# A change to a kernel

A Trainium2 kernel in raw Bass. Each change is traced through the code before it is run; then its result is given, and at the end why.

## The inputs

The reference program's inputs, by name, type and shape:

~~~text
x: float32 [32, 64, 512]
ctx_4096: float32 [32, 64, 512]
pos_BxS2: int32 [32, 64]
mask_BxSxS2_ik0: int32 [32, 64, 64]
L0_xattn_Wq: float32 [512, 4096]
L0_xattn_Wk: float32 [512, 1024]
L0_xattn_Wv: float32 [512, 1024]
L0_xattn_Wo: float32 [4096, 512]
L0_ffn_kernel: float32 [512, 512]
L0_ffn_bias: float32 [512]
~~~

## The kernel

This version passes the check below.

~~~python
from contextlib import ExitStack
import numpy as np
import concourse.bass as bass
from concourse import mybir
F32 = mybir.dt.float32
F32R = mybir.dt.float32r
BF16 = mybir.dt.bfloat16
FP16 = mybir.dt.float16
I32 = mybir.dt.int32
U32 = mybir.dt.uint32
U8 = mybir.dt.uint8
ALU = mybir.AluOpType
ACT = mybir.ActivationFunctionType
AX = mybir.AxisListType
HALVES = 2
GROUPS = 8
CHUNKS = 2
STEPS = HALVES * GROUPS * CHUNKS
PAIRS = 4 * STEPS
HALF = 8 * GROUPS
RAW = 4
WO_RING = 6
PROJ = 3
SCALE = float(1.0 / np.sqrt(np.float32(128.0)))
FIRST = -4
class Queue:
    def __init__(self, sem):
        self.sem, self.count, self.items = sem, 0, []
    def add(self, made, fn, *waits):
        self.items.append((fn, waits, made))
class Program:
    def __init__(self):
        self.at = {}
        self.prod = {}
    def done_by(self, queue, name):
        queue.count += 1
        assert name not in self.at, name
        self.at[name] = (queue.sem, queue.count)
    def issue(self, queue, eng):
        seen = {}
        for fn, waits, made in queue.items:
            for name in waits:
                if name is None:
                    continue
                sem, value = self.at[name]
                if seen.get(id(sem), 0) < value:
                    eng.wait_ge(sem, value)
                    seen[id(sem)] = value
            ins = fn(eng)
            if made is not None and ins is not None:
                ins.then_inc(queue.sem, 1)
def group_of(step):
    return (step // CHUNKS) % GROUPS
def build(nc, x, ctxT, pos, mask, wq, wk, wv, wo, fkT, fbias, table, eye, out):
    ctx = ExitStack()
    with ctx:
        def sb(name, shape, dt):
            return ctx.enter_context(nc.sbuf_tensor(name, shape, dt))
        def pb(name, shape):
            return ctx.enter_context(nc.psum_tensor(name, shape, F32))
        def sem(name):
            return ctx.enter_context(nc.semaphore(name))
        XH, XL = sb("XH", [128, 4, 1024], F32R), sb("XL", [128, 4, 1024], F32R)
        CH, CL = sb("CH", [128, 4, 1024], F32R), sb("CL", [128, 4, 1024], F32R)
        acc = sb("acc", [128, 8, 512], F32)
        COS, SIN = sb("COS", [128, 1024], F32), sb("SIN", [128, 1024], F32)
        qT = sb("qT", [128, 2, 8, 4, 64], F32)
        kT = sb("kT", [128, 2, 512], F32)
        VH, VL = sb("VH", [128, 8, 256], F32R), sb("VL", [128, 8, 256], F32R)
        QH, QL = sb("QH", [128, 4, 4, 128], F32R), sb("QL", [128, 4, 4, 128], F32R)
        KH, KL = sb("KH", [128, 4, 128], F32R), sb("KL", [128, 4, 128], F32R)
        UH, UL = sb("UH", [128, 4, 256], F32R), sb("UL", [128, 4, 256], F32R)
        OH, OL = sb("OH", [128, WO_RING, 512], F32R), sb("OL", [128, WO_RING, 512], F32R)
        raw = sb("raw", [128, RAW, 512], F32)
        AH, AL = sb("AH", [128, 2, 4, 128], F32R), sb("AL", [128, 2, 4, 128], F32R)
        t2 = sb("t2", [128, 512], F32)
        sm = sb("sm", [128, 2, 256], F32)
        PH, PL = sb("PH", [128, 256], F32R), sb("PL", [128, 256], F32R)
        ident = sb("ident", [128, 128], F32)
        mk = sb("mk", [128, 8, 128], U8)
        W4 = sb("W4", [128, 4, 512], BF16)
        bias = sb("bias", [128, 512], F32)
        FH, FL = sb("FH", [128, 4, 128], FP16), sb("FL", [128, 4, 128], FP16)
        tiny = sb("tiny", [128, 76], F32)
        st6, mv0, ve0, rs0 = tiny[:, 0:6], tiny[:, 6:8], tiny[:, 8:9], tiny[:, 9:10]
        mhalf, neg = tiny[:, 10:11], tiny[:, 11:12]
        nmx, rsum, rinv = tiny[:, 12:16], tiny[:, 16:20], tiny[:, 20:24]
        idx = tiny[:, 28:44]
        amax, pw = tiny[:, 44:60], tiny[:, 60:76]
        proj = pb("proj", [128, PROJ, 512])
        pS = pb("pS", [128, 512])
        pT = pb("pT", [128, 512])
        pV = pb("pV", [128, 2, 512])
        pO = pb("pO", [128, 512])
        P = Program()
        pe, act, dve, pool, sp = (Queue(sem("s_" + n)) for n in ("pe", "act", "dve", "pool", "sp"))
        names = {id(pe): "pe"}
        def add(queue, made, fn, *waits):
            if made is not None:
                P.done_by(queue, made)
            queue.add(made, fn, *waits)
        def dma(queue, name, dst, src, slot_sem, count, *waits):
            P.at[name] = (slot_sem, count)
            P.prod[(id(queue), len(queue.items))] = [name]
            queue.add(None, lambda e: (e.dma_start(dst, src).then_inc(slot_sem, 16), None)[1], *waits)
        s_eye, s_bias, s_pos = sem("s_eye"), sem("s_bias"), sem("s_pos")
        s_acc = [sem(f"s_acc{j}") for j in range(8)]
        s_out = [sem(f"s_out{j}") for j in range(8)]
        s_raw = [sem(f"s_raw{j}") for j in range(RAW)]
        s_cs = [sem(f"s_cs{j}") for j in range(8)]
        dma(sp, "POS", idx.bitcast(I32), pos, s_pos, 16)
        dma(sp, "X0", acc[:, 0, :], x[0], s_acc[0], 16)
        dma(sp, "EYE", ident[:, :], eye, s_eye, 16)
        for j in range(1, 4):
            dma(sp, f"X{j}", acc[:, j, :], x[j], s_acc[j], 16)
        add(dve, "MHALF", lambda e: e.memset(mhalf, -0.5))
        add(dve, "NEG", lambda e: e.memset(neg, -1.0e9))
        pf, pn = amax, pw
        add(dve, "IX1", lambda e: e.tensor_copy(pf, idx.bitcast(I32)), "POS")
        add(dve, "IX2", lambda e: e.tensor_scalar(pn, pf, 0.0, 512.0, ALU.is_lt, ALU.mult), "IX1")
        add(dve, "IX3", lambda e: e.tensor_tensor(pf, pf, pn, ALU.add), "IX2")
        add(dve, "IX4", lambda e: e.tensor_scalar(pn, pf, 0.0, 511.0, ALU.max, ALU.min), "IX3")
        add(dve, "IDX", lambda e: e.tensor_copy(idx.bitcast(U32), pn), "IX4")
        ring = {"n": 0, "free": [None] * RAW, "sem": [0] * RAW, "gather": [0] * 8}
        def hold(result=None):
            place = ring["n"] % RAW
            ring["n"] += 1
            free = ring["free"][place]
            assert free != "taken", "the ring comes round before the place is released"
            ring["free"][place] = result or "taken"
            return place, free
        def take(name, loads, result=None):
            place, free = hold(result)
            for i, (dst, src) in enumerate(loads(raw[:, place, :])):
                ring["sem"][place] += 16
                dma(sp, f"{name}.{i}" if i + 1 < len(loads(raw[:, place, :])) else name, dst, src,
                    s_raw[place], ring["sem"][place], free)
            return place
        def release(place, result):
            ring["free"][place] = result
        banks = {"n": 0, "free": [None] * PROJ}
        def bank():
            b = banks["n"] % PROJ
            banks["n"] += 1
            return b, banks["free"][b]
        def bank_free(b, result):
            banks["free"][b] = result
        t2_free = {"by": None}
        def split(name, hi, lo, src, view, free):
            place = take(name + ".raw", lambda r: [(view(r), src)])
            r = view(raw[:, place, :])
            add(act, name + ".hi", lambda e: e.copy(hi, r), name + ".raw", *free)
            add(pool, name, lambda e: e.tensor_tensor(lo, r, hi.bitcast(F32), ALU.subtract), name + ".hi")
            release(place, name)
        k4 = lambda r: r.rearrange("p (k d) -> p k d", k=4)
        def w_q(G, h):
            g = G % GROUPS
            split(f"WQ{G}.{h}", QH[:, h], QL[:, h], wq[4 * g + h], k4, [f"QP{4 * (2 * G - 1) + h}"] if G else [])
        def w_k(G):
            split(f"WK{G}", KH[:, :, :], KL[:, :, :], wk[G % GROUPS], k4, [f"KP{2 * G - 1}"] if G else [])
        def w_v(G):
            E = G - G % 2
            c = slice(128 * (G % 2), 128 * (G % 2) + 128)
            split(f"WV{G}", UH[:, :, c], UL[:, :, c], wv[G % GROUPS], k4, [f"VP{2 * E - 3}.3"] if E else [])
        def w_o(G, h):
            J = 4 * G + h
            r = J % WO_RING
            free = [f"OP{8 * ((J - WO_RING) // 4) + 7}"] if J >= WO_RING else []
            split(f"WO{G}.{h}", OH[:, r], OL[:, r], wo[4 * (G % GROUPS) + h], lambda v: v, free)
        def c_tile(s, t):
            T = 8 * (s // 16) + 4 * (s % 2) + t
            c = slice(512 * (s % 2) + 128 * t, 512 * (s % 2) + 128 * t + 128)
            free = [f"KP{s - 2}", f"VP{s - 4}.3"] if s >= 16 else []
            split(f"C{s}.{t}", CH[:, :, c], CL[:, :, c], ctxT[T], k4, free)
        def place_of(tag):
            if tag in ("LN0", "LN1", "LN2", "LN3"):
                T = int(tag[2:])
                return amax[:, 2 * T:2 * T + 2], amax[:, 8 + T:9 + T], amax[:, 12 + T:13 + T]
            return mv0, ve0, rs0
        def statistics(tag, src, factor, *waits):
            mv, ve, rs = place_of(tag)
            add(dve, tag + ".st", lambda e: e.bn_stats(st6, src), *waits)
            add(dve, tag + ".mv", lambda e: e.bn_aggr(mv, st6), tag + ".st")
            add(dve, tag + ".ve", lambda e: e.tensor_scalar(ve, mv[:, 1:2], 1e-5, 1.0 / factor ** 2, ALU.add, ALU.mult),
                tag + ".mv")
            add(pool, tag + ".rs", lambda e: e.tensor_tensor(rs, ve, mhalf, ALU.pow), tag + ".ve", "MHALF")
        def normalise(tag, dst, src, free):
            mv, ve, rs = place_of(tag)
            add(dve, tag + ".xn", lambda e: e.tensor_scalar(dst, src, mv[:, 0:1], rs, ALU.subtract, ALU.mult),
                tag + ".rs", free)
        def turn(tag, src, n, made_by):
            b, free = bank()
            def go(e):
                for k in range(n):
                    i = e.transpose(proj[:, b, 128 * k:128 * k + 128], src[:, 128 * k:128 * k + 128], ident[:, :])
                return i
            add(pe, tag, go, made_by, free, "EYE")
            return b, proj[:, b, 0:128 * n].rearrange("p (k t) -> p k t", k=n)
        def x_tile(s, t):
            j = 4 * (s % 2) + t
            T = 8 * (s // 16) + j
            if s < 16:
                src, here = acc[:, j, :], f"X{T}"
                place, free = hold(f"XT{T}")
            else:
                place, free = take(f"XR{T}", lambda r: [(r, x[T])], f"XT{T}"), None
                src, here = raw[:, place, :], f"XR{T}"
            dst = raw[:, place, :]
            statistics(f"LN{T}", src, 1.0, here)
            yield
            normalise(f"LN{T}", dst, src, free)
            yield
            b, v = turn(f"XT{T}", dst, 4, f"LN{T}.xn")
            c = slice(128 * j, 128 * j + 128)
            free = [f"QP{4 * (s - 2) + 3}"] if s >= 16 else []
            add(act, f"XH{T}", lambda e: e.copy(XH[:, :, c], v), f"XT{T}", *free)
            add(dve, f"XL{T}", lambda e: e.tensor_tensor(XL[:, :, c], v, XH[:, :, c].bitcast(F32), ALU.subtract),
                f"XH{T}")
            bank_free(b, f"XL{T}")
            yield
        def gather(T):
            if T < 8:
                place, free = T % RAW, None
                dst = qT[:, 1].rearrange("p a h t -> p (a h t)")[:, 256 * T:256 * T + 256]
            else:
                place, free = hold(f"CT{T}")
                dst = raw[:, place, 0:256]
            ring["gather"][T % 8] += 16
            s_g = s_cs[T % 8]
            P.at[f"CS{T}"] = (s_g, ring["gather"][T % 8])
            P.prod[(id(pool), len(pool.items))] = [f"CS{T}"]
            pool.add(None, lambda e: (e.indirect_dma_start(
                out=dst, out_offset=None, in_=table,
                in_offset=bass.IndirectOffsetOnAxis(ap=idx[:, T:T + 1].bitcast(U32), axis=0)
            ).then_inc(s_g, 16), None)[1], free, "IDX")
            gathered[T] = place, dst
        gathered = {}
        def rope_tile(s, t):
            j = 4 * (s % 2) + t
            T = 8 * (s // 16) + j
            place, src = gathered[T]
            b, v = turn(f"CT{T}", src, 2, f"CS{T}")
            c = slice(128 * j, 128 * j + 128)
            free = [f"QR{4 * (s - 2) + 3}.t", f"KR{s - 2}.t"] if s >= 16 else []
            add(act, f"COS{T}", lambda e: e.copy(COS[:, c], v[:, 0, :]), f"CT{T}", *free)
            add(act, f"SIN{T}", lambda e: e.copy(SIN[:, c], v[:, 1, :]), f"CT{T}")
            bank_free(b, f"SIN{T}")
        def mask_pair(half, j):
            m = HALF * half + j
            p = 8 * half + j
            place = take(f"MR{m}", lambda r: [
                (r[64 * i:64 * i + 64, 0:128].rearrange("q (b k) -> q b k", b=2).bitcast(I32),
                 mask[2 * p:2 * p + 2].rearrange("b q k -> q b k")) for i in range(2)])
            free = [f"SM{m - 8}"] if half else []
            add(dve, f"MK{m}", lambda e: e.tensor_scalar(mk[:, j, :], raw[:, place, 0:128].bitcast(I32), 0.0, None,
                                                         ALU.is_equal), f"MR{m}", *free)
            release(place, f"MK{m}")
        def three(e, dst, left, right, first=True, last=True):
            n = len(left)
            for k in range(n):
                (lh, ll), (rh, rl) = left[k], right[k]
                e.matmul(dst, lh, rh, start=first and k == 0, stop=False)
                e.matmul(dst, lh, rl, start=False, stop=False)
                i = e.matmul(dst, ll, rh, start=False, stop=last and k == n - 1)
            return i
        def rotate(tag, b, dst, j0, free):
            c = slice(512 * j0, 512 * j0 + 512)
            src = proj[:, b, :]
            add(dve, tag + ".c", lambda e: e.tensor_tensor(
                dst, src.rearrange("p (a t) -> p a t", t=64), COS[:, c].rearrange("p (a t) -> p a t", t=64), ALU.mult),
                *free)
            add(dve, None, lambda e: e.tensor_tensor(t2[0:64, :], src[64:128], SIN[64:128, c], ALU.mult),
                t2_free["by"])
            add(dve, tag + ".t", lambda e: e.tensor_tensor(t2[64:128, :], src[0:64], SIN[0:64, c], ALU.mult))
            bank_free(b, tag + ".t")
            add(pool, tag, lambda e: e.tensor_tensor(
                dst, dst, t2[:, :].rearrange("p (a t) -> p a t", t=64), ALU.add), tag + ".c", tag + ".t")
            t2_free["by"] = tag
        def tiles(s):
            return [8 * (s // 16) + 4 * (s % 2) + t for t in range(4)]
        def project_q(n):
            s, h = n // 4, n % 4
            G = s // 2
            b, free = bank()
            c = slice(512 * (s % 2), 512 * (s % 2) + 512)
            waits = [f"WQ{G}.{h}", free] + ([f"XL{T}" for T in tiles(s)] if h == 0 and s % 16 < 2 else [])
            add(pe, f"QP{n}", lambda e: three(e, proj[:, b, :], [(QH[:, h, k], QL[:, h, k]) for k in range(4)],
                                              [(XH[:, k, c], XL[:, k, c]) for k in range(4)]), *waits)
            need = [f"QP{n}"] + ([f"QK{4 * (s - 2) + 3}"] if s >= 2 else [])
            need += [f"SIN{T}" for T in tiles(s)] if h == 0 and s % 16 < 2 else []
            need += ["CT7"] if s == 1 else []
            rotate(f"QR{n}", b, qT[:, s % 2, :, h, :], s % 2, need)
        def project_k(s):
            G = s // 2
            b, free = bank()
            c = slice(512 * (s % 2), 512 * (s % 2) + 512)
            waits = [f"WK{G}", free] + ([f"C{s}.{t}" for t in range(4)] if s % 16 < 2 else [])
            add(pe, f"KP{s}", lambda e: three(e, proj[:, b, :], [(KH[:, k], KL[:, k]) for k in range(4)],
                                              [(CH[:, k, c], CL[:, k, c]) for k in range(4)]), *waits)
            need = [f"KP{s}"] + ([f"QK{4 * (s - 2) + 3}"] if s >= 2 else [])
            rotate(f"KR{s}", b, kT[:, s % 2, :].rearrange("p (a t) -> p a t", t=64), s % 2, need)
        def project_v(s, t):
            G = s // 2
            b, free = bank()
            j = 4 * (s % 2) + t
            c = slice(128 * j, 128 * j + 128)
            waits = [f"WV{G}", f"WV{G + 1}", f"C{s - s % 16 + s % 2}.{t}", free]
            add(pe, f"VP{s}.{t}", lambda e: three(e, proj[:, b, 0:256], [(CH[:, k, c], CL[:, k, c]) for k in range(4)],
                                                  [(UH[:, k, :], UL[:, k, :]) for k in range(4)]), *waits)
            add(act, f"VH{s}.{t}", lambda e: e.copy(VH[:, j, :], proj[:, b, 0:256]), f"VP{s}.{t}",
                *([f"PV{4 * (s - 2) + t}"] if s >= 2 else []))
            add(dve, f"VL{s}.{t}", lambda e: e.tensor_tensor(VL[:, j, :], proj[:, b, 0:256],
                                                             VH[:, j, :].bitcast(F32), ALU.subtract), f"VH{s}.{t}")
            bank_free(b, f"VL{s}.{t}")
        def scores(m):
            s, p = m // 4, m % 4
            def go(e):
                for hp in range(2):
                    for b in range(2):
                        i = e.matmul(pS[:, 128 * hp + 64 * b:128 * hp + 64 * b + 64],
                                     qT[:, s % 2, 2 * p + b, 2 * hp:2 * hp + 2, :].rearrange("p h t -> p (h t)"),
                                     kT[:, s % 2, 128 * p + 64 * b:128 * p + 64 * b + 64], start=True, stop=True)
                return i
            add(pe, f"QK{m}", go, f"QR{4 * s + 3}", f"KR{s}", f"SC{m - 1}" if m else None)
            v = sm[:, m % 2, :]
            add(act, f"SC{m}", lambda e: e.mul(v, pS[:, 0:256], SCALE), f"QK{m}", f"PT{m - 2}" if m >= 2 else None)
        def soft_max(m):
            v = sm[:, m % 2, :]
            v4 = v.rearrange("p (a k) -> p a k", a=4)
            j = m % 8
            add(dve, f"SM{m}", lambda e: e.copy_predicated(
                v.rearrange("p (h k) -> p h k", h=2), mk[:, j:j + 1, :].broadcast_to([128, 2, 128]),
                neg.unsqueeze(2).broadcast_to([128, 2, 128])), f"SC{m}", "NEG", f"MK{m - m % HALF + j}")
            add(dve, f"MX{m}", lambda e: e.tensor_reduce(nmx, v4, AX.X, ALU.max, negate=True), f"SM{m}")
            add(dve, f"SU{m}", lambda e: e.tensor_tensor(v4, v4, nmx.unsqueeze(2).broadcast_to([128, 4, 64]), ALU.add),
                f"MX{m}")
        def exponent(m):
            v = sm[:, m % 2, :]
            add(act, f"EX{m}", lambda e: e.activation(v, v, ACT.Exp), f"SU{m}")
        def divide(m):
            v4 = sm[:, m % 2, :].rearrange("p (a k) -> p a k", a=4)
            add(dve, f"RS{m}", lambda e: e.tensor_reduce(rsum, v4, AX.X, ALU.add), f"EX{m}")
            add(dve, f"RI{m}", lambda e: e.reciprocal(rinv, rsum), f"RS{m}")
            add(dve, f"PN{m}", lambda e: e.tensor_tensor(v4, v4, rinv.unsqueeze(2).broadcast_to([128, 4, 64]),
                                                         ALU.mult), f"RI{m}")
        def turn_p(m):
            def go(e):
                for hp in range(2):
                    i = e.transpose(pT[:, 128 * hp:128 * hp + 128], sm[:, m % 2, 128 * hp:128 * hp + 128], ident[:, :])
                return i
            add(pe, f"PT{m}", go, f"PN{m}", f"PL{m - 1}" if m else None)
        def turned_p(m):
            add(act, f"PH{m}", lambda e: e.copy(PH[:, :], pT[:, 0:256]), f"PT{m}", f"PV{m - 1}" if m else None)
        def turned_pl(m):
            add(dve, f"PL{m}", lambda e: e.tensor_tensor(PL[:, :], pT[:, 0:256], PH[:, :].bitcast(F32), ALU.subtract),
                f"PH{m}")
        def values(m):
            s, p = m // 4, m % 4
            G = s // 2
            j = 4 * (s % 2) + p
            c = slice(128 * (G % 2), 128 * (G % 2) + 128)
            sv = s - 2 * (G % 2)
            def go(e):
                for n, (a, w) in enumerate(((VH, PH), (VH, PL), (VL, PH))):
                    for b in range(2):
                        r = slice(64 * b, 64 * b + 64)
                        i = e.matmul(pV[:, b, 0:256], a[r, j, c], w[r, :], start=n == 0, stop=n == 2)
                return i
            add(pe, f"PV{m}", go, f"PL{m}", f"VL{sv}.{p}", f"AL{m - 1}" if m else None)
        def attended(m):
            d = AH[:, m % 2].rearrange("p h (b t) -> p b h t", b=2)
            v = pV[:, :, 0:256].rearrange("p b (h t) -> p b h t", h=4)
            add(act, f"AH{m}", lambda e: e.copy(d, v), f"PV{m}", f"OP{m - 2}" if m >= 2 else None)
        def attended_l(m):
            d = AH[:, m % 2].rearrange("p h (b t) -> p b h t", b=2).bitcast(F32)
            o = AL[:, m % 2].rearrange("p h (b t) -> p b h t", b=2)
            v = pV[:, :, 0:256].rearrange("p b (h t) -> p b h t", h=4)
            add(dve, f"AL{m}", lambda e: e.tensor_tensor(o, v, d, ALU.subtract), f"AH{m}")
        def project_o(m):
            G = m // 8
            rs_ = [(4 * G + h) % WO_RING for h in range(4)]
            if m % 8 == 0:
                for h in range(4):
                    add(pe, f"OP{m}" if h == 3 else None, lambda e, h=h: three(
                        e, pO[:, :], [(AH[:, m % 2, h], AL[:, m % 2, h])], [(OH[:, rs_[h]], OL[:, rs_[h]])],
                        h == 0, h == 3), f"AL{m}", f"WO{G}.{h}", f"AC{m - 1}" if m else None)
            else:
                add(pe, f"OP{m}", lambda e: three(e, pO[:, :], [(AH[:, m % 2, h], AL[:, m % 2, h]) for h in range(4)],
                                                  [(OH[:, r], OL[:, r]) for r in rs_]), f"AL{m}", f"AC{m - 1}")
        def accumulate(m):
            j = m % 8
            T = 8 * (m // HALF) + j
            first = m % HALF < 8
            add(dve, f"AC{m}", lambda e: e.tensor_tensor(acc[:, j, :], pO[:, :], acc[:, j, :], ALU.add), f"OP{m}",
                (f"X{T}b" if T in (6, 7) else f"X{T}") if first else f"AC{m - 8}", f"LN{T}.xn" if first and T < 8 else None)
        def ffn_tile(m):
            j = m % 8
            place, free = hold(f"FT{m}")
            dst = raw[:, place, :]
            statistics(f"LF{m}", acc[:, j, :], 1024.0, f"AC{m}")
            yield
            normalise(f"LF{m}", dst, acc[:, j, :], free)
            yield
            b, v = turn(f"FT{m}", dst, 4, f"LF{m}.xn")
            prev = m - 1 if m % 8 else m - HALF + 7
            add(act, f"FH{m}", lambda e: e.copy(FH[:, :, :], v), f"FT{m}", f"FM{prev}" if prev >= 56 else None)
            add(dve, f"FL{m}", lambda e: e.tensor_tensor(FL[:, :, :], v, FH[:, :, :], ALU.subtract), f"FH{m}")
            bank_free(b, f"FL{m}")
            yield
        def ffn(m):
            j = m % 8
            T = 8 * (m // HALF) + j
            b, free = bank()
            def go(e):
                for k in range(4):
                    e.matmul(proj[:, b, :], FH[:, k], W4[:, k], start=k == 0, stop=False)
                    i = e.matmul(proj[:, b, :], FL[:, k], W4[:, k], start=False, stop=k == 3)
                return i
            add(pe, f"FM{m}", go, f"FL{m}", free, *[f"W4.{i}" for i in range(4)])
            add(dve, f"FA{m}", lambda e: e.tensor_tensor(acc[:, j, :], proj[:, b, :], acc[:, j, :], ALU.add), f"FM{m}")
            bank_free(b, f"FA{m}")
            add(dve, f"FB{m}", lambda e: e.tensor_tensor(acc[:, j, :], acc[:, j, :], bias[:, :], ALU.add), f"FA{m}", "BIAS")
            dma(sp, f"OUT{T}", out[T], acc[:, j, :], s_out[j], 16 * (m // HALF + 1), f"FB{m}")
        A, B = acc[:, 6, :], acc[:, 7, :]
        last_quant = {"by": None}
        def quantise(i):
            place = take(f"FK{i}", lambda r: [(r, fkT[i])])
            w = raw[:, place, :]
            w3 = w.rearrange("p (b k) -> p b k", k=32)
            A3 = A.rearrange("p (b k) -> p b k", k=32)
            bc = lambda a: a.unsqueeze(2).broadcast_to([128, 16, 32])
            t = f"Q{i}."
            g16 = tiny[:, 12:28]
            seq = [
                lambda e: e.tensor_reduce(amax, w3, AX.X, ALU.max, apply_absolute_value=True),
                lambda e: e.tensor_scalar(amax, amax, 1e-30, None, ALU.max),
                lambda e: e.tensor_scalar(pw.bitcast(I32)[:, 0:16], amax.bitcast(I32), 0x7F800000, None, ALU.bitwise_and),
                lambda e: e.scalar_tensor_tensor(g16, pw, 1.5, amax, ALU.mult, ALU.is_lt),
                lambda e: e.tensor_scalar(g16, g16, 0.25, 0.25, ALU.mult, ALU.add),
                lambda e: e.tensor_tensor(pw, pw, g16, ALU.mult),
                lambda e: e.tensor_scalar(g16.bitcast(I32), pw.bitcast(I32), -1.0, float(0x7F000000), ALU.mult, ALU.add),
                lambda e: e.tensor_tensor(w3, w3, bc(g16), ALU.mult),
                lambda e: e.tensor_scalar(A.bitcast(I32), w.bitcast(I32), 0x7FFFFFFF, None, ALU.bitwise_and),
                lambda e: e.tensor_scalar(B, A, 5.0, 2.0, ALU.is_gt, ALU.mult),
                lambda e: e.scalar_tensor_tensor(B, A, 3.5, B, ALU.is_gt, ALU.add),
                lambda e: e.scalar_tensor_tensor(B, A, 2.5, B, ALU.is_gt, ALU.add),
                lambda e: e.tensor_scalar(B, B, 2.0, None, ALU.mult),
                lambda e: e.scalar_tensor_tensor(B, A, 1.75, B, ALU.is_gt, ALU.add),
                lambda e: e.scalar_tensor_tensor(B, A, 1.25, B, ALU.is_gt, ALU.add),
                lambda e: e.scalar_tensor_tensor(B, A, 0.75, B, ALU.is_gt, ALU.add),
                lambda e: e.scalar_tensor_tensor(B, A, 0.25, B, ALU.is_gt, ALU.add),
                lambda e: e.tensor_scalar(pw, pw, 0.5 / 1024.0, None, ALU.mult),
                lambda e: e.tensor_tensor(A3, B.rearrange("p (b k) -> p b k", k=32), bc(pw), ALU.mult),
                lambda e: e.scalar_tensor_tensor(B.bitcast(U32), w.bitcast(U32), 0x80000000, A.bitcast(U32),
                                                 ALU.bitwise_and, ALU.bitwise_or),
            ]
            for n, fn in enumerate(seq):
                add(dve, f"{t}{n}", fn, f"{t}{n - 1}" if n else f"FK{i}",
                    *((last_quant["by"], "LN6.xn", "LN7.xn") if n == 0 else ()))
            release(place, f"{t}{len(seq) - 1}")
        def quantised(i):
            t = f"Q{i}."
            b, v = turn(t + "T", B, 4, f"{t}19")
            add(act, f"W4.{i}", lambda e: e.copy(W4[:, :, 128 * i:128 * i + 128], v), t + "T")
            bank_free(b, f"W4.{i}")
            last_quant["by"] = t + "T"
        def load_x(half, j):
            T = 8 * half + j
            again = j in (6, 7)
            waits = [f"OUT{T - 8}"] if half else []
            dma(sp, f"X{T}", acc[:, j, :], x[T], s_acc[j], 16 * (half + 1 + (half and again)), *waits)
        def load_x_again(j):
            dma(sp, f"X{j}b", acc[:, j, :], x[j], s_acc[j], 32, last_quant["by"])
        jobs = {}
        def at(slot, *job):
            jobs.setdefault(max(slot, FIRST), []).append(job)
        for G in range(HALVES * GROUPS):
            for h in range(0 if G else 1, 3):
                at(8 * G - 3 + h, w_q, G, h)
            at(8 * G - 1, w_k, G)
            at(8 * G + 1, w_q, G, 3)
            if G % 2 == 0:
                at(8 * G + 1, w_v, G)
                at(8 * G + 2, w_v, G + 1)
            at(8 * G + 3, w_o, G, 0)
            at(8 * G + 4, w_o, G, 1)
            at(8 * G + 8, w_o, G, 2)
            at(8 * G + 8, w_o, G, 3)
        for half in range(HALVES):
            s = 16 * half
            for t in range(4):
                at(4 * (s - 1) + t if half else (-2, -1, 0, 0)[t], c_tile, s, t)
                at(4 * s + t - (1 if half else 0) + (0 if half else 1), c_tile, s + 1, t)
            for j in range(8):
                at(4 * s + 1 + j if not half else 4 * s - 2 + j, mask_pair, half, j)
        end = PAIRS + 13
        first = [x_tile(0, t) for t in range(4)]
        for t in range(4):
            gather(t)
            next(first[t])
        for t in range(4):
            next(first[t])
        for t in range(4):
            next(first[t])
            if t == 0:
                w_q(0, 0)
        gather(4)
        for t in range(4):
            rope_tile(0, t)
        for n in range(FIRST, end):
            m = n - 5
            if 0 <= n - 9 < PAIRS:
                accumulate(n - 9)
            staged = []
            if 0 <= n - 10 < PAIRS and (n - 10) % HALF >= 56:
                staged.append(ffn_tile(n - 10))
            s = (n + 4) // 4
            if s % 16 < 2 and 0 < s < STEPS:
                staged.append(x_tile(s, (n + 4) % 4))
            if len(staged) == 1:
                next(staged[0])
            early = jobs.get(n, [])
            for job in [q for q in early if q[0] is w_o and q[2] >= 2]:
                job[0](*job[1:])
            if 0 <= n < PAIRS:
                project_q(n)
            if 0 <= m < PAIRS:
                scores(m)
                soft_max(m)
            for i, tile in enumerate(staged):
                if len(staged) > 1:
                    next(tile)
                next(tile)
            if 0 <= m - 1 < PAIRS:
                turn_p(m - 1)
                turned_p(m - 1)
            if 0 <= m < PAIRS:
                exponent(m)
                divide(m)
            if 0 <= m - 2 < PAIRS:
                values(m - 2)
            if 0 <= m - 1 < PAIRS:
                turned_pl(m - 1)
            if 0 <= m - 2 < PAIRS:
                attended(m - 2)
                attended_l(m - 2)
            for job in [q for q in early if not (q[0] is w_o and q[2] >= 2)]:
                job[0](*job[1:])
            s = (n + 4) // 4
            if s % 16 < 2 and 0 < s < STEPS:
                rope_tile(s, (n + 4) % 4)
            s = (n + 5) // 4
            if s % 16 < 2 and 0 < s < STEPS and 8 * (s // 16) + 4 * (s % 2) + (n + 5) % 4 != 4:
                gather(8 * (s // 16) + 4 * (s % 2) + (n + 5) % 4)
            if 0 <= n < PAIRS and n % 4 == 1:
                project_k(n // 4)
            s, t = (n - 3) // 4, (n - 3) % 4
            if 0 <= s < STEPS and group_of(s) % 2 == 0:
                project_v(s, t)
            if 0 <= n - 11 < PAIRS and (n - 11) % HALF >= 56:
                ffn(n - 11)
            for tile in staged:
                next(tile)
            if n in (4, 6, 8, 10):
                quantised((n - 4) // 2)
            if 0 <= n - 8 < PAIRS:
                project_o(n - 8)
            if n == FIRST:
                for j in range(4, 8):
                    load_x(0, j)
                dma(sp, "BIAS", bias[:, :], fbias, s_bias, 16)
            if n in (3, 5, 7, 9):
                quantise((n - 3) // 2)
            if n == 10:
                load_x_again(6)
                load_x_again(7)
            if 62 <= n - 7 < 70:
                load_x(1, n - 7 - 62)
        for T in (8 * (HALVES - 1) + j for j in range(8)):
            sp.add(None, lambda e: None, f"OUT{T}")
        block = ctx.enter_context(nc.Block())
        @block.sync
        def _(eng):
            P.issue(sp, eng)
        @block.tensor
        def _(eng):
            P.issue(pe, eng)
        @block.scalar
        def _(eng):
            P.issue(act, eng)
        @block.vector
        def _(eng):
            P.issue(dve, eng)
        @block.gpsimd
        def _(eng):
            P.issue(pool, eng)
def rope_table():
    inv = (np.float32(1.0) / np.float32(10000.0) ** (np.arange(0, 128, 2, dtype=np.float32) / np.float32(128)))
    f = np.arange(512, dtype=np.float32)[:, None] * inv.astype(np.float32)[None, :]
    c, s = np.cos(f), np.sin(f)
    return np.ascontiguousarray(np.concatenate([c, c, s, -s], axis=1).astype(np.float32))
def kernel(x, ctx_4096, pos_BxS2, mask_BxSxS2_ik0, L0_xattn_Wq, L0_xattn_Wk, L0_xattn_Wv, L0_xattn_Wo,
           L0_ffn_kernel, L0_ffn_bias):
    import concourse.bacc as _bacc
    from concourse.bass_utils import run_bass_kernel_spmd as _run
    nc = _bacc.Bacc("TRN2", target_bir_lowering=False, num_devices=1)
    c = np.ascontiguousarray
    wide = lambda w: c(np.asarray(w).reshape(4, 128, -1, 128).transpose(2, 1, 0, 3))
    arrays = {
        "x": c(np.asarray(x).reshape(16, 128, 512)),
        "ctxT": c(np.asarray(ctx_4096).reshape(16, 128, 4, 128).transpose(0, 3, 2, 1)),
        "pos": c(np.asarray(pos_BxS2).reshape(16, 128).T),
        "mask": c(np.asarray(mask_BxSxS2_ik0)),
        "wq": wide(L0_xattn_Wq),
        "wk": wide(L0_xattn_Wk),
        "wv": wide(L0_xattn_Wv),
        "wo": c(np.asarray(L0_xattn_Wo).reshape(32, 128, 512)),
        "fkT": c(np.asarray(L0_ffn_kernel).T.reshape(4, 128, 512)),
        "fbias": c(np.broadcast_to(np.asarray(L0_ffn_bias)[None, :], (128, 512))),
        "table": rope_table(),
        "eye": np.eye(128, dtype=np.float32),
    }
    aps = [nc.dram_tensor(n, a.shape, mybir.dt.from_np(a.dtype), kind="ExternalInput").ap() for n, a in arrays.items()]
    out = nc.dram_tensor("out", (16, 128, 512), F32, kind="ExternalOutput").ap()
    build(nc, *aps, out)
    r = _run(nc, [arrays], core_ids=[0])
    return np.asarray(r.results[0]["out"]).reshape(32, 64, 512)
~~~

## The check

Each version is built for the chip and then run in the instruction-level simulator with its race detector on. The run must end, and the outputs must be finite and agree with the reference within bounds. A version can fail by a data race, a semaphore race, a deadlock, NaN or inf, wrong values, a read of memory that it has not written, or a refusal by the build. The simulator fills memory that was never written with NaN and refuses most reads of bytes that still belong to an earlier tile.

## Change 1, to the kernel above

~~~diff
--- before.py
+++ after.py
@@ -66,7 +66,8 @@
         COS, SIN = sb("COS", [128, 1024], F32), sb("SIN", [128, 1024], F32)
         qT = sb("qT", [128, 2, 8, 4, 64], F32)
         kT = sb("kT", [128, 2, 512], F32)
-        VH, VL = sb("VH", [128, 8, 256], F32R), sb("VL", [128, 8, 256], F32R)
+        VS, PS = sb("VS", [128, 2, 8, 256], F32R), sb("PS", [128, 2, 256], F32R)
+        ROWS = slice(0, 64), slice(64, 128)
         QH, QL = sb("QH", [128, 4, 4, 128], F32R), sb("QL", [128, 4, 4, 128], F32R)
         KH, KL = sb("KH", [128, 4, 128], F32R), sb("KL", [128, 4, 128], F32R)
         UH, UL = sb("UH", [128, 4, 256], F32R), sb("UL", [128, 4, 256], F32R)
@@ -74,13 +75,13 @@
         raw = sb("raw", [128, RAW, 512], F32)
         AH, AL = sb("AH", [128, 2, 4, 128], F32R), sb("AL", [128, 2, 4, 128], F32R)
         t2 = sb("t2", [128, 512], F32)
+        PL = sb("PL", [128, 256], F32R)
         sm = sb("sm", [128, 2, 256], F32)
-        PH, PL = sb("PH", [128, 256], F32R), sb("PL", [128, 256], F32R)
         ident = sb("ident", [128, 128], F32)
         mk = sb("mk", [128, 8, 128], U8)
         W4 = sb("W4", [128, 4, 512], BF16)
-        bias = sb("bias", [128, 512], F32)
-        FH, FL = sb("FH", [128, 4, 128], FP16), sb("FL", [128, 4, 128], FP16)
+        F = sb("F", [128, 1024], FP16)
+        FH, FL = (F[:, 512 * i:512 * i + 512].rearrange("p (k t) -> p k t", k=4) for i in range(2))
         tiny = sb("tiny", [128, 76], F32)
         st6, mv0, ve0, rs0 = tiny[:, 0:6], tiny[:, 6:8], tiny[:, 8:9], tiny[:, 9:10]
         mhalf, neg = tiny[:, 10:11], tiny[:, 11:12]
@@ -103,7 +104,8 @@
             P.at[name] = (slot_sem, count)
             P.prod[(id(queue), len(queue.items))] = [name]
             queue.add(None, lambda e: (e.dma_start(dst, src).then_inc(slot_sem, 16), None)[1], *waits)
-        s_eye, s_bias, s_pos = sem("s_eye"), sem("s_bias"), sem("s_pos")
+        s_fk = sem("s_fk")
+        s_eye, s_pos = sem("s_eye"), sem("s_pos")
         s_acc = [sem(f"s_acc{j}") for j in range(8)]
         s_out = [sem(f"s_out{j}") for j in range(8)]
         s_raw = [sem(f"s_raw{j}") for j in range(RAW)]
@@ -307,10 +309,14 @@
             waits = [f"WV{G}", f"WV{G + 1}", f"C{s - s % 16 + s % 2}.{t}", free]
             add(pe, f"VP{s}.{t}", lambda e: three(e, proj[:, b, 0:256], [(CH[:, k, c], CL[:, k, c]) for k in range(4)],
                                                   [(UH[:, k, :], UL[:, k, :]) for k in range(4)]), *waits)
-            add(act, f"VH{s}.{t}", lambda e: e.copy(VH[:, j, :], proj[:, b, 0:256]), f"VP{s}.{t}",
-                *([f"PV{4 * (s - 2) + t}"] if s >= 2 else []))
-            add(dve, f"VL{s}.{t}", lambda e: e.tensor_tensor(VL[:, j, :], proj[:, b, 0:256],
-                                                             VH[:, j, :].bitcast(F32), ALU.subtract), f"VH{s}.{t}")
+            free = [f"PV{4 * (s - 2) + t}"] if s >= 2 else []
+            for i in range(2):
+                add(act, f"VH{s}.{t}.{i}", lambda e, i=i: e.copy(VS[ROWS[i], i, j, :], proj[ROWS[i], b, 0:256]),
+                    f"VP{s}.{t}", *free)
+            for i in range(2):
+                add(dve, f"VL{s}.{t}" if i else None, lambda e, i=i: e.tensor_tensor(
+                    VS[ROWS[1 - i], i, j, :], proj[ROWS[i], b, 0:256], VS[ROWS[i], i, j, :].bitcast(F32),
+                    ALU.subtract), f"VH{s}.{t}.{i}")
             bank_free(b, f"VL{s}.{t}")
         def scores(m):
             s, p = m // 4, m % 4
@@ -348,12 +354,20 @@
                 for hp in range(2):
                     i = e.transpose(pT[:, 128 * hp:128 * hp + 128], sm[:, m % 2, 128 * hp:128 * hp + 128], ident[:, :])
                 return i
-            add(pe, f"PT{m}", go, f"PN{m}", f"PL{m - 1}" if m else None)
+            add(pe, f"PT{m}", go, f"PN{m}", *([f"PL{m - 1}", f"PX{m - 1}"] if m else []))
         def turned_p(m):
-            add(act, f"PH{m}", lambda e: e.copy(PH[:, :], pT[:, 0:256]), f"PT{m}", f"PV{m - 1}" if m else None)
+            for i in range(2):
+                add(act, f"PH{m}.{i}", lambda e, i=i: e.copy(PS[ROWS[i], i, :], pT[ROWS[i], 0:256]), f"PT{m}",
+                    f"PV{m - 1}" if m else None)
+        def turned_px(m):
+            for i in range(2):
+                add(act, f"PX{m}" if i else None, lambda e, i=i: e.copy(
+                    PS[ROWS[1 - i], i, :], PS[ROWS[i], i, :].bitcast(F32)), f"PH{m}.{i}")
         def turned_pl(m):
-            add(dve, f"PL{m}", lambda e: e.tensor_tensor(PL[:, :], pT[:, 0:256], PH[:, :].bitcast(F32), ALU.subtract),
-                f"PH{m}")
+            for i in range(2):
+                add(dve, f"PL{m}" if i else None, lambda e, i=i: e.tensor_tensor(
+                    PL[ROWS[i], :], pT[ROWS[i], 0:256], PS[ROWS[i], i, :].bitcast(F32),
+                    ALU.subtract), f"PH{m}.{i}")
         def values(m):
             s, p = m // 4, m % 4
             G = s // 2
@@ -361,12 +375,12 @@
             c = slice(128 * (G % 2), 128 * (G % 2) + 128)
             sv = s - 2 * (G % 2)
             def go(e):
-                for n, (a, w) in enumerate(((VH, PH), (VH, PL), (VL, PH))):
-                    for b in range(2):
-                        r = slice(64 * b, 64 * b + 64)
-                        i = e.matmul(pV[:, b, 0:256], a[r, j, c], w[r, :], start=n == 0, stop=n == 2)
+                for b in range(2):
+                    r = ROWS[b]
+                    e.matmul(pV[:, b, 0:256], VS[:, b, j, c], PS[:, b, :], start=True, stop=False)
+                    i = e.matmul(pV[:, b, 0:256], VS[r, b, j, c], PL[r, :], start=False, stop=True)
                 return i
-            add(pe, f"PV{m}", go, f"PL{m}", f"VL{sv}.{p}", f"AL{m - 1}" if m else None)
+            add(pe, f"PV{m}", go, f"PL{m}", f"PX{m}", f"VL{sv}.{p}", f"AL{m - 1}" if m else None)
         def attended(m):
             d = AH[:, m % 2].rearrange("p h (b t) -> p b h t", b=2)
             v = pV[:, :, 0:256].rearrange("p b (h t) -> p b h t", h=4)
@@ -392,7 +406,7 @@
             T = 8 * (m // HALF) + j
             first = m % HALF < 8
             add(dve, f"AC{m}", lambda e: e.tensor_tensor(acc[:, j, :], pO[:, :], acc[:, j, :], ALU.add), f"OP{m}",
-                (f"X{T}b" if T in (6, 7) else f"X{T}") if first else f"AC{m - 8}", f"LN{T}.xn" if first and T < 8 else None)
+                f"X{T}" if first else f"AC{m - 8}", f"LN{T}.xn" if first and T < 8 else None)
         def ffn_tile(m):
             j = m % 8
             place, free = hold(f"FT{m}")
@@ -403,7 +417,7 @@
             yield
             b, v = turn(f"FT{m}", dst, 4, f"LF{m}.xn")
             prev = m - 1 if m % 8 else m - HALF + 7
-            add(act, f"FH{m}", lambda e: e.copy(FH[:, :, :], v), f"FT{m}", f"FM{prev}" if prev >= 56 else None)
+            add(act, f"FH{m}", lambda e: e.copy(FH[:, :, :], v), f"FT{m}", f"FM{prev}" if prev >= 56 else "Q7.T")
             add(dve, f"FL{m}", lambda e: e.tensor_tensor(FL[:, :, :], v, FH[:, :, :], ALU.subtract), f"FH{m}")
             bank_free(b, f"FL{m}")
             yield
@@ -416,31 +430,34 @@
                     e.matmul(proj[:, b, :], FH[:, k], W4[:, k], start=k == 0, stop=False)
                     i = e.matmul(proj[:, b, :], FL[:, k], W4[:, k], start=False, stop=k == 3)
                 return i
-            add(pe, f"FM{m}", go, f"FL{m}", free, *[f"W4.{i}" for i in range(4)])
-            add(dve, f"FA{m}", lambda e: e.tensor_tensor(acc[:, j, :], proj[:, b, :], acc[:, j, :], ALU.add), f"FM{m}")
+            add(pe, f"FM{m}", go, f"FL{m}", free, *[f"W4.{i}" for i in range(8)])
+            place = take(f"FC{m}", lambda r: [(r, fbias)])
+            add(pool, f"FB{m}", lambda e: e.tensor_tensor(acc[:, j, :], acc[:, j, :], raw[:, place, :], ALU.add),
+                f"LF{m}.xn", f"FC{m}")
+            release(place, f"FB{m}")
+            add(dve, f"FA{m}", lambda e: e.tensor_tensor(acc[:, j, :], proj[:, b, :], acc[:, j, :], ALU.add), f"FM{m}", f"FB{m}")
             bank_free(b, f"FA{m}")
-            add(dve, f"FB{m}", lambda e: e.tensor_tensor(acc[:, j, :], acc[:, j, :], bias[:, :], ALU.add), f"FA{m}", "BIAS")
-            dma(sp, f"OUT{T}", out[T], acc[:, j, :], s_out[j], 16 * (m // HALF + 1), f"FB{m}")
-        A, B = acc[:, 6, :], acc[:, 7, :]
-        last_quant = {"by": None}
+            dma(sp, f"OUT{T}", out[T], acc[:, j, :], s_out[j], 16 * (m // HALF + 1), f"FA{m}")
+        A, B = (F[:, 512 * i:512 * i + 512].bitcast(F32) for i in range(2))
+        last_quant = {"by": None, "load": None}
         def quantise(i):
-            place = take(f"FK{i}", lambda r: [(r, fkT[i])])
-            w = raw[:, place, :]
-            w3 = w.rearrange("p (b k) -> p b k", k=32)
-            A3 = A.rearrange("p (b k) -> p b k", k=32)
-            bc = lambda a: a.unsqueeze(2).broadcast_to([128, 16, 32])
+            b3 = lambda a: a.rearrange("p (b k) -> p b k", k=32)
+            A3, B3, AI = b3(A), b3(B), A.bitcast(I32)
+            bc = lambda a: a.unsqueeze(2).broadcast_to([128, 8, 32])
             t = f"Q{i}."
-            g16 = tiny[:, 12:28]
-            seq = [
-                lambda e: e.tensor_reduce(amax, w3, AX.X, ALU.max, apply_absolute_value=True),
-                lambda e: e.tensor_scalar(amax, amax, 1e-30, None, ALU.max),
-                lambda e: e.tensor_scalar(pw.bitcast(I32)[:, 0:16], amax.bitcast(I32), 0x7F800000, None, ALU.bitwise_and),
-                lambda e: e.scalar_tensor_tensor(g16, pw, 1.5, amax, ALU.mult, ALU.is_lt),
-                lambda e: e.tensor_scalar(g16, g16, 0.25, 0.25, ALU.mult, ALU.add),
-                lambda e: e.tensor_tensor(pw, pw, g16, ALU.mult),
-                lambda e: e.tensor_scalar(g16.bitcast(I32), pw.bitcast(I32), -1.0, float(0x7F000000), ALU.mult, ALU.add),
-                lambda e: e.tensor_tensor(w3, w3, bc(g16), ALU.mult),
-                lambda e: e.tensor_scalar(A.bitcast(I32), w.bitcast(I32), 0x7FFFFFFF, None, ALU.bitwise_and),
+            src, c = fkT[i // 2][:, 256 * (i % 2):256 * (i % 2) + 256], slice(128 * (i // 2), 128 * (i // 2) + 128)
+            g, p = amax[:, 0:8], pw[:, 0:8]
+            pi, gi = p.bitcast(I32), g.bitcast(I32)
+            steps = [
+                lambda e: e.tensor_reduce(g, A3, AX.X, ALU.max, apply_absolute_value=True),
+                lambda e: e.tensor_scalar(g, g, 1e-30, None, ALU.max),
+                lambda e: e.tensor_scalar(pi, gi, 0x7F800000, None, ALU.bitwise_and),
+                lambda e: e.scalar_tensor_tensor(g, p, 1.5, g, ALU.mult, ALU.is_lt),
+                lambda e: e.tensor_scalar(g, g, 0.25, 0.25, ALU.mult, ALU.add),
+                lambda e: e.tensor_tensor(p, p, g, ALU.mult),
+                lambda e: e.tensor_scalar(gi, pi, -1.0, float(0x7F000000), ALU.mult, ALU.add),
+                lambda e: e.tensor_tensor(A3, A3, bc(g), ALU.mult),
+                lambda e: e.tensor_scalar(AI, AI, 0x7FFFFFFF, None, ALU.bitwise_and),
                 lambda e: e.tensor_scalar(B, A, 5.0, 2.0, ALU.is_gt, ALU.mult),
                 lambda e: e.scalar_tensor_tensor(B, A, 3.5, B, ALU.is_gt, ALU.add),
                 lambda e: e.scalar_tensor_tensor(B, A, 2.5, B, ALU.is_gt, ALU.add),
@@ -449,28 +466,32 @@
                 lambda e: e.scalar_tensor_tensor(B, A, 1.25, B, ALU.is_gt, ALU.add),
                 lambda e: e.scalar_tensor_tensor(B, A, 0.75, B, ALU.is_gt, ALU.add),
                 lambda e: e.scalar_tensor_tensor(B, A, 0.25, B, ALU.is_gt, ALU.add),
-                lambda e: e.tensor_scalar(pw, pw, 0.5 / 1024.0, None, ALU.mult),
-                lambda e: e.tensor_tensor(A3, B.rearrange("p (b k) -> p b k", k=32), bc(pw), ALU.mult),
-                lambda e: e.scalar_tensor_tensor(B.bitcast(U32), w.bitcast(U32), 0x80000000, A.bitcast(U32),
-                                                 ALU.bitwise_and, ALU.bitwise_or),
+                lambda e: e.tensor_scalar(p, p, 0.5 / 1024.0, None, ALU.mult),
+                lambda e: e.tensor_tensor(A3, B3, bc(p), ALU.mult),
             ]
-            for n, fn in enumerate(seq):
-                add(dve, f"{t}{n}", fn, f"{t}{n - 1}" if n else f"FK{i}",
-                    *((last_quant["by"], "LN6.xn", "LN7.xn") if n == 0 else ()))
-            release(place, f"{t}{len(seq) - 1}")
-        def quantised(i):
-            t = f"Q{i}."
-            b, v = turn(t + "T", B, 4, f"{t}19")
-            add(act, f"W4.{i}", lambda e: e.copy(W4[:, :, 128 * i:128 * i + 128], v), t + "T")
+            dma(sp, f"FK{i}", A, src, s_fk, 16 * (i + 1), last_quant["load"])
+            for n, fn in enumerate(steps):
+                add(dve, f"{t}{n}", fn, f"{t}{n - 1}" if n else f"FK{i}", last_quant["by"] if n == 9 else None)
+                if n > 7 or n in (0, 4):
+                    yield
+            place = take(f"FS{i}", lambda r: [(r[:, 0:256], src)])
+            add(dve, t + "B", lambda e: e.scalar_tensor_tensor(
+                B.bitcast(U32), raw[:, place, 0:256].bitcast(U32), 0x80000000, A.bitcast(U32),
+                ALU.bitwise_and, ALU.bitwise_or), f"{t}18", f"FS{i}")
+            release(place, t + "B")
+            last_quant["load"] = t + "B"
+            yield
+            yield
+            yield
+            b, v = turn(t + "T", B, 2, t + "B")
+            add(act, f"W4.{i}", lambda e: e.copy(W4[:, 2 * (i % 2):2 * (i % 2) + 2, c], v), t + "T")
             bank_free(b, f"W4.{i}")
             last_quant["by"] = t + "T"
+            yield
         def load_x(half, j):
             T = 8 * half + j
-            again = j in (6, 7)
             waits = [f"OUT{T - 8}"] if half else []
-            dma(sp, f"X{T}", acc[:, j, :], x[T], s_acc[j], 16 * (half + 1 + (half and again)), *waits)
-        def load_x_again(j):
-            dma(sp, f"X{j}b", acc[:, j, :], x[j], s_acc[j], 32, last_quant["by"])
+            dma(sp, f"X{T}", acc[:, j, :], x[T], s_acc[j], 16 * (half + 1), *waits)
         jobs = {}
         def at(slot, *job):
             jobs.setdefault(max(slot, FIRST), []).append(job)
@@ -494,6 +515,7 @@
             for j in range(8):
                 at(4 * s + 1 + j if not half else 4 * s - 2 + j, mask_pair, half, j)
         end = PAIRS + 13
+        weights = (None for i in range(8) for _ in quantise(i))
         first = [x_tile(0, t) for t in range(4)]
         for t in range(4):
             gather(t)
@@ -534,14 +556,14 @@
             if 0 <= m - 1 < PAIRS:
                 turn_p(m - 1)
                 turned_p(m - 1)
+                turned_pl(m - 1)
             if 0 <= m < PAIRS:
                 exponent(m)
                 divide(m)
+            if 0 <= m - 1 < PAIRS:
+                turned_px(m - 1)
             if 0 <= m - 2 < PAIRS:
                 values(m - 2)
-            if 0 <= m - 1 < PAIRS:
-                turned_pl(m - 1)
-            if 0 <= m - 2 < PAIRS:
                 attended(m - 2)
                 attended_l(m - 2)
             for job in [q for q in early if not (q[0] is w_o and q[2] >= 2)]:
@@ -561,19 +583,14 @@
                 ffn(n - 11)
             for tile in staged:
                 next(tile)
-            if n in (4, 6, 8, 10):
-                quantised((n - 4) // 2)
+            if n >= 12:
+                for _ in range(3):
+                    next(weights, None)
             if 0 <= n - 8 < PAIRS:
                 project_o(n - 8)
             if n == FIRST:
                 for j in range(4, 8):
                     load_x(0, j)
-                dma(sp, "BIAS", bias[:, :], fbias, s_bias, 16)
-            if n in (3, 5, 7, 9):
-                quantise((n - 3) // 2)
-            if n == 10:
-                load_x_again(6)
-                load_x_again(7)
             if 62 <= n - 7 < 70:
                 load_x(1, n - 7 - 62)
         for T in (8 * (HALVES - 1) + j for j in range(8)):
~~~

### Trace

1. Hunks in order.
- `VH, VL` become `VS` [128,2,8,256]; `PS` [128,2,256] and `ROWS` are added.
- `PL` moves; `PH` and `bias` go; `FH, FL` become views of `F` [128,1024] fp16.
- `s_fk` is added and `s_bias` goes.
- `project_v`: two ACT copies and two DVE subtracts on half partitions, on bank `proj[b]`.
- `turn_p` also waits on `PX`. `turned_p`, `turned_px` and `turned_pl` are split by halves, on `pT`, `PS` and `PL`.
- `values`: two matmuls per `pV` bank.
- `accumulate` drops `X6b` and `X7b`.
- `FH` waits on `Q7.T`.
- `ffn`: the bias comes through the `raw` ring, `FB` runs on pool, `FA` follows it.
- `A, B` alias `F`. `quantise` becomes a generator of 8 half tiles.
- `load_x` counts change and `load_x_again` goes.
- Loop: `turned_pl` moves up, `turned_px` is added, three `next(weights)` run per trip from n=12.

2. SBUF, in bytes per partition.
- XH, XL, CH, CL 65536; acc 16384; COS and SIN 8192; qT 16384; kT 4096.
- QH and QL 16384; KH and KL 4096; UH and UL 8192; OH and OL 24576; raw 8192; AH and AL 8192.
- t2 2048; sm 2048; ident 512; mk 1024; W4 4096; F 2048; tiny 304.
- These sum to 192304.
- Before: VH and VL 16384, PH and PL 2048, bias 2048, total 212784.
- After: VS 16384, PS 2048, PL 1024, total 211760.
- The new total is 1024 below the passing one, so it fits.

3. `project_v` bank access. Does ACT read `proj[b]` while DVE reads it?
- ACT issues `VH.0` (partitions 0-63), then `VH.1` (64-127). DVE i=0 waits on `VH.0` and reads `proj[0:64]`; it can overlap `VH.1`, which reads `proj[64:128]` of the same bank.
- The Trainium skill, "PSUM — Partial Sum Buffer", states that two engines collide per bank and 32-partition quadrant, and that different quadrants of one bank ran clean.
- Quadrants 0-1 against 2-3 are disjoint. DVE i=1 waits on `VH.1`.
- SBUF side: DVE i=0 writes `VS[64:128,0,j]`, ACT `VH.1` writes `VS[64:128,1,j]`. These are different bytes.
- The subtract has one PSUM input and one SBUF input with the same start partition. Its output starts at partition 64 or 0, the form `rotate` uses with `t2[0:64]` from `src[64:128]`, so the lanes map 64 to 64.
- The write over old `VS` is covered by `PV{4(s-2)+t}` through `VH`.

4. `pT` access. Is there a collision here?
- DVE `PL` i=0 reads `pT[0:64]` after `PH.0`, while `PH.1` reads `pT[64:128]`. The quadrants are disjoint again.
- `PX` copies `PS[0:64,0]` to `PS[64:128,0]` after `PH.0`, and the mirror after `PH.1`. Both read only SBUF, and DVE only reads those source bytes.
- `PT{m+1}` waits on `PL{m}` and `PX{m}`, which imply both `PH`.
- `PH{m}` waits on `PV{m-1}`, so the writes of `PS` and `PL` follow the last matmul that read them.
- The unnamed i=0 instruction is followed by the named i=1 on the same queue. That page calls the ScalarE and VectorE queues strict FIFO, and the two write disjoint bytes; the named increment is taken as covering both.

5. Queue order within trip n, with m=n-5.
- PE: `PT{m-1}`, then `PV{m-2}`.
- ACT: `PH{m-1}` (needs `PV{m-2}`), `EX{m}`, `PX{m-1}`, `AH{m-2}`.
- DVE: `SU{m}`, `PL{m-1}`, `RS{m}`, `AL{m-2}`.
- `PV{m-2}` needs `PL{m-2}`, `PX{m-2}` and `AL{m-3}`, all from the earlier trip. `PT{m-1}` needs `PN{m-1}`, `PL{m-2}` and `PX{m-2}`, also earlier.
- The chain runs PT, PV, PH, PL, with no cycle.

6. Values of `PV`.
- b=0: `VS[:,0]` is [Vh rows 0-63; Vl of rows 0-63] and `PS[:,0]` is [Ph; Ph]. The product is Vh·Ph + Vl·Ph. The second matmul adds `VS[0:64,0]`·`PL[0:64]` = Vh·Pl.
- b=1: `VS[64:128,1]` = Vh and `VS[0:64,1]` = Vl, and the result is the same three terms.
- Each bank has its own start=True, with M=128 and N=256.
- Order: full b0, half tile (rows 0-63) into b0, full b1, half tile (rows 64-127) into b1. The two half-row tiles target different banks. A K=128 matmul and a K=64 matmul share a bank, but they overlap in array rows, so they are not concurrent disjoint row tiles.

7. The generator count.
- Yields for n in 0, 4 and 8..18 give 13. Three follow `B`, and one follows the turn, so 17 per tile and 136 in all.
- At three per trip from n=12, call 136 falls at n = 12 + 45 = 57 (calls 136-138). It emits `Q7.T` and `W4.7`.
- The first `ffn_tile` is m=56 at n=66, where `prev`=55 selects `"Q7.T"`. The name exists.
- `Q7.T` implies `Q7.B`, the last read of `A` and write of `B`, so `FH` and `FL` overwrite `F` safely.
- For m=120, `prev`=63.

8. Ordering inside `quantise`.
- `FK{i}` waits on `Q{i-1}.B`, the last reader of `A`. `s_fk` has one DMA in flight, with values 16..128.
- Step 9 first writes `B` and waits on `Q{i-1}.T`.
- `FS` is taken and released with no yield between, so the ring never finds it "taken".
- `turn` takes a bank and `bank_free` follows before the yield.
- The `FK` wait blocks SP only on DVE work emitted earlier.

9. The scratch `g = amax[:,0:8]`, `p = pw[:,0:8]`.
- `amax[0:8]` holds the `mv` of LN0-3 and the index temporaries from the prologue. The DVE read them in `IX4` and `LN0..3.xn`; `IDX` read `pw`.
- `Q0.0` waits only on `FK0`. Is the write ordered after those reads?
- They run on the same engine, about 16 trips earlier. Many DVE instructions between them wait on the DVE's own semaphore at higher counts (for example `MX` on `SM`), which orders them.
- Pool's `LN.rs` touches `amax[8:16]`, not these columns.
- The old `g16` alias on `nmx`, `rsum` and `rinv` is gone, so interleaving with softmax is harmless. `place_of` for LN8 and above uses `mv0`.
- Step 3 reads and writes `g` in place, elementwise. Step 6 rewrites `g` from `pi`. The arithmetic matches the old sequence.
- The sign now comes from the unscaled weight, and the scale is positive.
- `W4[:,2(i%2):+2, c]` receives k blocks 0-1 or 2-3 of `fkT[i//2]`, as before.

10. The tail.
- `FB` (pool) writes `acc[j]` after `LF.xn`, which follows `.rs`, `.st` and `AC`. `FA` waits on `FM` and `FB`. `OUT` waits on `FA`.
- The sum is acc + bias + ffn.
- Ring at n=67: `hold(FT57)` stores its result name. `FT57` is emitted later in the trip than `take(FC56)`. If four ring advances fell between, SP would wait on `FT57`.
- Counted from `FT57`: the x_tile take (s=17 at n=64..67), jobs, a gather, then FC. At n=67 there are `XR`, `w_o` 0, `mask_pair` 5 and `FC56`. Gather: s=18 gives none. `c_tile` slots end at 66.
- `FC56` is the fourth advance after `FT57`, so it lands on the place of `FT57` and waits on `FT57`.

11. Does that close a cycle?
- On SP, `FC56` waits on `FT57` (PE). On PE, `FM56` comes before `FT57`; `FM56` needs `FL56`, a bank and `W4`, none behind `FC56`.
- `FT57` needs `LF57.xn`, emitted earlier on DVE, and `bank()`.
- Banks at n=67: QP67, CT (rope), VP16.0 (s=16, t=0), FM56, then FT57 and XT.
- With PROJ=3, FT57 takes the bank of CT and XT takes the bank of VP. Neither waits on `FA56`.
- `FT57` completes, then `FC56`, `FB56` and `FA56` follow. `FL57` sits behind `FA56` on DVE and feeds nothing upstream of it.
- At n=68..70 there is no `XR`, and the jobs are at most two, so `FC` does not wrap onto the `FT` of its own trip. At n=69..72 the `w_q` and `w_k` jobs add one each, which still gives three advances or fewer.

12. Load counts: `s_acc[j]` reaches 16 and then 32 for every j, since the reload is gone. `acc[6]` and `acc[7]` are no longer clobbered.

13. Weighing. No certain fault was found. The riskiest new access is the ACT and DVE overlap on one bank of `pT` and `proj`, kept apart by the `ROWS` split and the waits on `PH{m}.{i}` and `VH{s}.{t}.{i}`. A detector that tracks whole banks would report a race there. The forecast is a pass.

Verdict before the run: it passes the check (chance of passing: 57 in 100).

### Result

The version passed the check.

## Why change 1 passed

A near version failed with a data race:

~~~text
PsumBankConflict: PSUM bank conflict (core 0): Activation READ(pT) and the earlier DVE READ(pT) both use PSUM bank 4, partitions 0-31, and nothing orders them: the earlier instruction is DVE instruction #95 and engine Activation is only synchronized with DVE instructions through #94.
Prior Instruction I-9551 : DVE TensorTensor wait:S[s_act]>=52 out=[dt.float32r@PL_set:[[256, 64], [1, 256]]] in=[dt.float32@pT_set:[[512, 64], [1, 256]], dt.float32@PS_set:[[512, 64], [1, 256]]] op=AluOpType.subtract 
Current Instruction I-7369 : ACT TensorCopy out=[dt.float32r@PS_set+32768:[[512, 64], [1, 256]]] in=[dt.float32@pT_set:[[512, 64], [1, 256]]] 
~~~

From that version to this one:

~~~diff
--- before.py
+++ after.py
@@ -362,5 +362,6 @@
         def turned_px(m):
             for i in range(2):
-                add(act, f"PX{m}" if i else None, lambda e, i=i: e.copy(PS[ROWS[1 - i], i, :], pT[ROWS[i], 0:256]))
+                add(act, f"PX{m}" if i else None, lambda e, i=i: e.copy(
+                    PS[ROWS[1 - i], i, :], PS[ROWS[i], i, :].bitcast(F32)), f"PH{m}.{i}")
         def turned_pl(m):
             for i in range(2):
@@ -480,4 +481,5 @@
             release(place, t + "B")
             last_quant["load"] = t + "B"
+            yield
             yield
             yield
~~~

The riskiest place is the PSUM bank of `pT`, which ACT and DVE now both read by partition halves. The deciding rule is in the Trainium skill, "PSUM — Partial Sum Buffer": two engines must not use one bank and 32-partition quadrant at once, reads included, while different quadrants may overlap. The message checks at the same grain: bank 4, partitions 0-31.

In the near version, `turned_px` copied `e.copy(PS[ROWS[1 - i], i, :], pT[ROWS[i], 0:256])` with no wait. The message pairs an ACT copy from `pT` into `PS` (I-7369) with a DVE subtract that reads `pT` and writes `PL` (I-9551). These are likely the i=0 instructions of `turned_px` and `turned_pl`. The subtract waits only on `PH{m}.0`, and nothing made the later ACT copy wait for it.

This version's `PX` reads `PS[ROWS[i], i, :].bitcast(F32)` from SBUF after `PH{m}.{i}`. ACT's only reads of `pT` are then the two `PH` copies. Each DVE half waits on the copy of its own partitions, so the only overlap left is partitions 0-63 against 64-127. `PT{m+1}` waits on `PL{m}` and `PX{m}` before TensorE rewrites the bank. The original kernel was protected by `PL` waiting on the single `PH{m}`. Behaviour on the chip: not run.

The trace in hindsight. The forecast was right, for the right cause. Step 4 decided it: `PX` reads only SBUF. The pass settles step 13's doubt about a whole-bank detector.

False in step 7: "`prev`=55". At m=56, `m % 8` is 0, so `prev` is `m - HALF + 7` = -1; it is below 56 all the same, so `"Q7.T"` is selected and the conclusion stands. Step 10's count holds: no gather runs at n=67, and `XR`, `w_o`, `mask_pair` and `FC56` make four advances.

False in step 11: "At n=69..72 the `w_q` and `w_k` jobs add one each". These jobs fall at n=69..71 only, with both `w_q` 2 and `w_k` at n=71; n=72 has two `w_o` jobs instead. With `FC` that is three advances at n=71 and at n=72, inside the step's bound.

Step 4's cover of the unnamed i=0 write rested on queue order, not on a stated completion rule.

To carry over. When a change adds a ScalarE or VectorE read of a PSUM tile, list every other engine's access to the same bank and quadrant, reads included. Then find the wait that orders each pair, or confirm that their partitions lie in different quadrants.
